# DLRM tower: MLP moved one slot later, chunk loops unrolled in Python, and a separate home for the last chunk's z

A Trainium2 kernel in raw Bass, reviewed for correctness before it was run.

## The reference

~~~python
import numpy as np
import jax
import jax.numpy as jnp
def _softmax(x, axis=-1):
    return jax.nn.softmax(x, axis=axis)
def _gelu(x):
    return jax.nn.gelu(x, approximate=True)
def _silu(x):
    return jax.nn.silu(x)
def _sigmoid(x):
    return jax.nn.sigmoid(x)
def _layernorm(x, axis=-1, eps=1e-05):
    m = jnp.mean(x, axis=axis, keepdims=True)
    v = jnp.var(x, axis=axis, keepdims=True)
    return (x - m) / jnp.sqrt(v + eps)
def _scatter_add(tgt, idx, src, axis=0):
    return tgt.at[idx].add(src)
def _segment_sum(src, seg, n):
    return jax.ops.segment_sum(src, seg, n)
kernel_name = 'mk_dlrm_tower_d1_rec_r8_2b71e3'
def setup_inputs(seed: int=0):
    np.random.seed(seed)
    _w = jnp.asarray
    def _rec_inputs():
        import jax
        import jax.numpy as jnp
        _tk = jax.random.key(seed)
        ids = jnp.stack([jax.random.randint(jax.random.fold_in(_tk, 200 + f), (2048,), 0, v, jnp.int32) for f, v in enumerate([1000, 1000, 125000, 1250, 1000, 12500, 12500, 12500, 1000, 1000, 1000, 12500, 1000, 1250, 12500, 12500, 1000, 1250, 12500, 1000, 12500, 1000, 12500, 1250, 1000, 1000])], axis=1)
        tbl_0 = 0.05 * jax.random.normal(jax.random.fold_in(_tk, 500 + 0), (1000, 128), jnp.float32)
        tbl_1 = 0.05 * jax.random.normal(jax.random.fold_in(_tk, 500 + 1), (1000, 128), jnp.float32)
        tbl_2 = 0.05 * jax.random.normal(jax.random.fold_in(_tk, 500 + 2), (125000, 128), jnp.float32)
        tbl_3 = 0.05 * jax.random.normal(jax.random.fold_in(_tk, 500 + 3), (1250, 128), jnp.float32)
        tbl_4 = 0.05 * jax.random.normal(jax.random.fold_in(_tk, 500 + 4), (1000, 128), jnp.float32)
        tbl_5 = 0.05 * jax.random.normal(jax.random.fold_in(_tk, 500 + 5), (12500, 128), jnp.float32)
        tbl_6 = 0.05 * jax.random.normal(jax.random.fold_in(_tk, 500 + 6), (12500, 128), jnp.float32)
        tbl_7 = 0.05 * jax.random.normal(jax.random.fold_in(_tk, 500 + 7), (12500, 128), jnp.float32)
        tbl_8 = 0.05 * jax.random.normal(jax.random.fold_in(_tk, 500 + 8), (1000, 128), jnp.float32)
        tbl_9 = 0.05 * jax.random.normal(jax.random.fold_in(_tk, 500 + 9), (1000, 128), jnp.float32)
        tbl_10 = 0.05 * jax.random.normal(jax.random.fold_in(_tk, 500 + 10), (1000, 128), jnp.float32)
        tbl_11 = 0.05 * jax.random.normal(jax.random.fold_in(_tk, 500 + 11), (12500, 128), jnp.float32)
        tbl_12 = 0.05 * jax.random.normal(jax.random.fold_in(_tk, 500 + 12), (1000, 128), jnp.float32)
        tbl_13 = 0.05 * jax.random.normal(jax.random.fold_in(_tk, 500 + 13), (1250, 128), jnp.float32)
        tbl_14 = 0.05 * jax.random.normal(jax.random.fold_in(_tk, 500 + 14), (12500, 128), jnp.float32)
        tbl_15 = 0.05 * jax.random.normal(jax.random.fold_in(_tk, 500 + 15), (12500, 128), jnp.float32)
        tbl_16 = 0.05 * jax.random.normal(jax.random.fold_in(_tk, 500 + 16), (1000, 128), jnp.float32)
        tbl_17 = 0.05 * jax.random.normal(jax.random.fold_in(_tk, 500 + 17), (1250, 128), jnp.float32)
        tbl_18 = 0.05 * jax.random.normal(jax.random.fold_in(_tk, 500 + 18), (12500, 128), jnp.float32)
        tbl_19 = 0.05 * jax.random.normal(jax.random.fold_in(_tk, 500 + 19), (1000, 128), jnp.float32)
        tbl_20 = 0.05 * jax.random.normal(jax.random.fold_in(_tk, 500 + 20), (12500, 128), jnp.float32)
        tbl_21 = 0.05 * jax.random.normal(jax.random.fold_in(_tk, 500 + 21), (1000, 128), jnp.float32)
        tbl_22 = 0.05 * jax.random.normal(jax.random.fold_in(_tk, 500 + 22), (12500, 128), jnp.float32)
        tbl_23 = 0.05 * jax.random.normal(jax.random.fold_in(_tk, 500 + 23), (1250, 128), jnp.float32)
        tbl_24 = 0.05 * jax.random.normal(jax.random.fold_in(_tk, 500 + 24), (1000, 128), jnp.float32)
        tbl_25 = 0.05 * jax.random.normal(jax.random.fold_in(_tk, 500 + 25), (1000, 128), jnp.float32)
        _rk = jax.random.fold_in(_tk, 7)
        r_dense_features = -0.000520686 + 1.00062 * jax.random.normal(jax.random.fold_in(_rk, 101), (2048, 128), jnp.float32)
        W_top1 = 0.0405887 * jax.random.normal(jax.random.fold_in(_tk, 801), (607, 512), jnp.float32)
        W_top2 = 0.0441942 * jax.random.normal(jax.random.fold_in(_tk, 802), (512, 256), jnp.float32)
        W_top3 = 0.0625 * jax.random.normal(jax.random.fold_in(_tk, 803), (256, 1), jnp.float32)
        b_top1 = jnp.zeros((512,), jnp.float32)
        b_top2 = jnp.zeros((256,), jnp.float32)
        return (r_dense_features, ids, tbl_0, tbl_1, tbl_2, tbl_3, tbl_4, tbl_5, tbl_6, tbl_7, tbl_8, tbl_9, tbl_10, tbl_11, tbl_12, tbl_13, tbl_14, tbl_15, tbl_16, tbl_17, tbl_18, tbl_19, tbl_20, tbl_21, tbl_22, tbl_23, tbl_24, tbl_25, W_top1, b_top1, W_top2, b_top2, W_top3)
    r_dense_features, ids, tbl_0, tbl_1, tbl_2, tbl_3, tbl_4, tbl_5, tbl_6, tbl_7, tbl_8, tbl_9, tbl_10, tbl_11, tbl_12, tbl_13, tbl_14, tbl_15, tbl_16, tbl_17, tbl_18, tbl_19, tbl_20, tbl_21, tbl_22, tbl_23, tbl_24, tbl_25, W_top1, b_top1, W_top2, b_top2, W_top3 = _rec_inputs()
    def _L0_rec_setup():
        import jax, jax.numpy as jnp
        import numpy as np
        B, F, D = (2048, 26, 128)
        key = jax.random.key(seed)
        k1, k2 = jax.random.split(key)
        dense_features = jax.random.normal(k1, (B, D), dtype=jnp.float32)
        sparse_values = jax.random.normal(k2, (B, F, D), dtype=jnp.float32)
        return {'dense_features': dense_features, 'sparse_values': sparse_values}
    _L0_rec_all = _L0_rec_setup()
    _L0_rec_in = {k: v for k, v in _L0_rec_all.items() if k in ()}
    del _L0_rec_all
    return {'r_dense_features': r_dense_features, 'ids': ids, 'tbl_0': tbl_0, 'tbl_1': tbl_1, 'tbl_2': tbl_2, 'tbl_3': tbl_3, 'tbl_4': tbl_4, 'tbl_5': tbl_5, 'tbl_6': tbl_6, 'tbl_7': tbl_7, 'tbl_8': tbl_8, 'tbl_9': tbl_9, 'tbl_10': tbl_10, 'tbl_11': tbl_11, 'tbl_12': tbl_12, 'tbl_13': tbl_13, 'tbl_14': tbl_14, 'tbl_15': tbl_15, 'tbl_16': tbl_16, 'tbl_17': tbl_17, 'tbl_18': tbl_18, 'tbl_19': tbl_19, 'tbl_20': tbl_20, 'tbl_21': tbl_21, 'tbl_22': tbl_22, 'tbl_23': tbl_23, 'tbl_24': tbl_24, 'tbl_25': tbl_25, 'W_top1': W_top1, 'b_top1': b_top1, 'W_top2': W_top2, 'b_top2': b_top2, 'W_top3': W_top3}
def reference(r_dense_features, ids, tbl_0, tbl_1, tbl_2, tbl_3, tbl_4, tbl_5, tbl_6, tbl_7, tbl_8, tbl_9, tbl_10, tbl_11, tbl_12, tbl_13, tbl_14, tbl_15, tbl_16, tbl_17, tbl_18, tbl_19, tbl_20, tbl_21, tbl_22, tbl_23, tbl_24, tbl_25, W_top1, b_top1, W_top2, b_top2, W_top3):
    import jax
    import jax.numpy as jnp
    def _L0_rec_ref(dense_features, sparse_values):
        import jax, jax.numpy as jnp
        import numpy as np
        B, F, D = (2048, 26, 128)
        sd = jnp.einsum('bfd,bd->bf', sparse_values, dense_features)
        ss = jnp.einsum('bfd,bgd->bfg', sparse_values, sparse_values)
        iu, ju = jnp.triu_indices(F, k=1)
        pairs = ss[:, iu, ju]
        return jnp.concatenate([dense_features, sd, pairs], axis=1)
    e = jnp.stack([tbl_0[ids[:, 0]], tbl_1[ids[:, 1]], tbl_2[ids[:, 2]], tbl_3[ids[:, 3]], tbl_4[ids[:, 4]], tbl_5[ids[:, 5]], tbl_6[ids[:, 6]], tbl_7[ids[:, 7]], tbl_8[ids[:, 8]], tbl_9[ids[:, 9]], tbl_10[ids[:, 10]], tbl_11[ids[:, 11]], tbl_12[ids[:, 12]], tbl_13[ids[:, 13]], tbl_14[ids[:, 14]], tbl_15[ids[:, 15]], tbl_16[ids[:, 16]], tbl_17[ids[:, 17]], tbl_18[ids[:, 18]], tbl_19[ids[:, 19]], tbl_20[ids[:, 20]], tbl_21[ids[:, 21]], tbl_22[ids[:, 22]], tbl_23[ids[:, 23]], tbl_24[ids[:, 24]], tbl_25[ids[:, 25]]], axis=1)
    z = _L0_rec_ref(r_dense_features, e)
    z = z.reshape(z.shape[0], -1)
    h = jnp.concatenate([z, r_dense_features], axis=1)
    h = jnp.maximum(h @ W_top1 + b_top1, 0.0)
    h = jnp.maximum(h @ W_top2 + b_top2, 0.0)
    y = h @ W_top3
    return y
_drawn_inputs = setup_inputs
def setup_inputs(seed=0):
    import zlib
    import numpy as np
    out = dict(_drawn_inputs(seed))
    spreads = {'b_top1': (0.0, 0.1), 'b_top2': (0.0, 0.1)}
    factors = {}
    for name, (base, spread) in spreads.items():
        noise = np.random.default_rng([zlib.crc32(name.encode()), seed]).standard_normal(out[name].shape)
        drawn = base * np.exp(spread * noise) if base else spread * noise
        out[name] = jnp.asarray(drawn.astype(out[name].dtype))
    for name, factor in factors.items():
        out[name] = (out[name] * factor).astype(out[name].dtype)
    return out
~~~

## The kernel before

This version passed the check below.

~~~python
import concourse.bass as bass
from concourse import mybir
from concourse.alu_op_type import AluOpType as ALU
from contextlib import ExitStack
B, F, D = 2048, 26, 128
ROWS = [1000, 1000, 125000, 1250, 1000, 12500, 12500, 12500, 1000, 1000, 1000, 12500, 1000,
        1250, 12500, 12500, 1000, 1250, 12500, 1000, 12500, 1000, 12500, 1250, 1000, 1000]
N1, N2 = 512, 256
P = 128
NF = F + 1
SMALL = min(ROWS)
LOOKUPS = (10, 9)
NO = max(LOOKUPS)
ONEHOT = [f for f in range(F) if ROWS[f] == SMALL][:NO]
GATHERED = [[f for f in range(F) if f not in ONEHOT[:k]] for k in LOOKUPS]
CH = 256
TILES = CH // P
NCH = B // CH
Q = 4
NI = NF
QS = CH // Q
PACK = 2
TILE = P // (Q // PACK)
UNITS = -(-max(len(fs) for fs in GATHERED) // 2)
NR = 2 * UNITS - 1
def units(fs):
    pairs = len(fs) - UNITS
    return [fs[2 * u:2 * u + 2] for u in range(pairs)] + [[f] for f in fs[2 * pairs:]]
UNIT = [units(fs) for fs in GATHERED]
RPP = 8
TP = SMALL // RPP
GPU = 8
GUNITS = QS // GPU
NJ = NF - 1
PAIRS = NF * (NF - 1) // 2
DIST = NF // 2
ZC = -(-PAIRS // P)
ZR = PAIRS // ZC
ZI = ZR // DIST
EARLY = 5
IDS = [[(0, 1), (1, EARLY), (EARLY, k)] for k in LOOKUPS]
LAYER2, LAYER3 = 4, 5
START = ("i0 s0 s1 i1 s2 l0 s3 l1 r0 i2 s4 l2 s5 l3 r1 s6 l4 s7 l5 r2 s8 l6 s9 l7 r3 j0 l8 j1 l9 r4 f "
         "n0 r5 n1 n2 r6 n3 n4 r7 j2 r8")
SLOT = ["d0 j0 d1 l5 d2 d3 r0 l6 d4 d5 l7 d6 d7 r1 j1 l8 l9 r2 n0 n1 r3 f n2 n3 r4 m0 m1 r5 n4 j2 m2 r6 m3 r7 m4 r8 m5",
        "d0 j0 d1 l5 d2 d3 r0 l6 d4 d5 l7 d6 d7 r1 j1 l8 r2 n0 n1 r3 f n2 n3 r4 n4 m0 r5 m1 j2 m2 r6 m3 r7 m4 r8 m5"]
SLOT_LAST = "d0 d1 l5 d2 d3 r0 l6 d4 d5 l7 d6 d7 r1 l8 r2 f r3 r4 m0 r5 m1 r6 m2 m3 r7 m4 m5 r8"
DOTS = "d0 d1 d2 d3 d4 d5 d6 d7"
MLP = "m0 m1 m2 m3 m4 m5"
WEIGHT_DMAS = ZC + 6
DMA = 16
def steps(order):
    return [(step[0], int(step[1:] or 0)) for step in order.split()]
def before(h, par):
    return sum(LOOKUPS) * h + sum(LOOKUPS[:par])
def following(h, par):
    return (h, 1) if par == 0 else (h + 1, 0)
def pair(row):
    i, d = divmod(row, DIST)
    if i == NF - 1:
        return NJ - DIST + d, NF - 1
    i, j = divmod(i * (NJ + 1) + d + 1, NJ)
    return min(i, j), max(i, j)
assert sorted(pair(row) for row in range(PAIRS)) == [(a, b) for a in range(NF) for b in range(a + 1, NF)]
Z_DMAS = ZC + 2
def dlrm_tower(nc, dense_t, dense_f, idx, ids_t, tables, w1, b1, w2, b2, w3, y):
    fp32, fp32r, i32, i16 = mybir.dt.float32, mybir.dt.float32r, mybir.dt.int32, mybir.dt.int16
    ACT = mybir.ActivationFunctionType
    dots_dram = nc.dram_tensor("dots_scratch", (2, NI * (NJ + 1), CH), fp32, kind="Internal").ap()
    ctx = ExitStack()
    with ctx:
        def sb(name, shape, dt):
            return ctx.enter_context(nc.sbuf_tensor(name, shape, dt))
        def ps(name, shape, dt):
            return ctx.enter_context(nc.psum_tensor(name, shape, dt))
        def sem(name):
            return ctx.enter_context(nc.semaphore(name))
        feat = sb("feat", [P, 2, CH, NF], fp32)
        table_hi = sb("table_hi", [P, NO, RPP * D], fp32r)
        table_lo = sb("table_lo", [P, NO, RPP * D], fp32r)
        onehot = sb("onehot", [P, 2, RPP, CH], fp32r)
        ids_bc = sb("ids_bc", [P, NO, CH], i16)
        rows = sb("rows", [P, NR, TILES, D], fp32)
        dense_sb = sb("dense_sb", [P, CH], fp32)
        idx_sb = sb("idx_sb", [P, 2, NR * TILES], i32)
        dots = sb("dots", [P, PACK * NJ * QS], fp32)
        zt = sb("zt", [P, ZC + 1, CH], fp32)
        w1_sb = sb("w1_sb", [P, ZC + 1, N1], fp32)
        w2_sb = sb("w2_sb", [P, N1 // P, N2], fp32)
        w3_sb = sb("w3_sb", [P, N2 // P], fp32)
        b1_sb = sb("b1_sb", [P, N1 // P], fp32)
        b2_sb = sb("b2_sb", [P, N2 // P], fp32)
        h1 = sb("h1", [P, N1 // P, CH], fp32)
        y_sb = sb("y_sb", [P, B // P], fp32)
        row_i = sb("row_i", [P, 1], i32)
        row_f = sb("row_f", [P, 1], fp32)
        ident = sb("ident", [P, P], fp32)
        diag = h1[:, 2, 0:P].bitcast(i32)
        w1_dense2 = h1[:, 0:2, :].rearrange("p a b -> p (a b)")
        def raw_table(u):
            if u == NO - 1:
                return zt[:].rearrange("p c b -> p (c b)")
            home, slot = (dots[:], u) if u < 3 else (feat[:, 1].rearrange("p b f -> p (b f)"), u - 3)
            return home[:, slot * RPP * D:(slot + 1) * RPP * D]
        tr_ps = ps("tr_ps", [P, 2, CH], fp32)
        oh_ps = ps("oh_ps", [P, 2, 512], fp32)
        dot_ps = ps("dot_ps", [P, 2, 512], fp32)
        mlp_ps = ps("mlp_ps", [P, 2, 512], fp32)
        def h2_half(x):
            return zt[:, x, :]
        def lookup_place(u):
            return u % 2
        def lookup_back(par, u):
            return 1 if par == 0 and u == 0 else 2
        def lookup_psum(u):
            return oh_ps[:, lookup_place(u), 0:CH]
        idx_loaded = [sem(f"idx_loaded{p}") for p in range(2)]
        ids_loaded = [sem(f"ids_loaded{j}") for j in range(len(IDS[0]))]
        rows_loaded = [sem(f"rows_loaded{u}") for u in range(UNITS)]
        dense_loaded = sem("dense_loaded")
        table_loaded = [sem(f"table_loaded{u}") for u in range(NO)]
        dense_out = sem("dense_out")
        weights_loaded = sem("weights_loaded")
        slot_free = sem("slot_free")
        iotas_made = sem("iotas_made")
        ids_shifted = sem("ids_shifted")
        row_f_made = sem("row_f_made")
        ident_made = sem("ident_made")
        hi_made = sem("hi_made")
        lo_made = sem("lo_made")
        w1_summed = sem("w1_summed")
        onehot_made = sem("onehot_made")
        transposed = sem("transposed")
        transposed_out = sem("transposed_out")
        looked_up = sem("looked_up")
        looked_up_out = sem("looked_up_out")
        dots_done = sem("dots_done")
        dots_out_act = sem("dots_out_act")
        dots_out_dve = sem("dots_out_dve")
        dots_stored = sem("dots_stored")
        z_loaded = sem("z_loaded")
        l1_done = sem("l1_done")
        h1_made = sem("h1_made")
        l2_done = sem("l2_done")
        h2_made = sem("h2_made")
        l3_done = sem("l3_done")
        y_made = sem("y_made")
        y_stored = sem("y_stored")
        def chunk(h, par):
            return 2 * h + par
        def feat_view(par, f0, nf, step):
            v = feat[:, par].rearrange("p b f -> p f b")
            return v[:, f0:f0 + step * (nf - 1) + 1:step]
        def dots_of(h, par):
            if isinstance(h, int) and chunk(h, par) == NCH - 1:
                return rows[:].rearrange("p f t d -> p (f t d)")[:, 0:PACK * NJ * QS]
            return dots[:]
        def dot_rows(t):
            return slice(TILE * t, TILE * t + PACK * NI)
        def dot_copy(h, par, v, t):
            dst = dots_of(h, par)[dot_rows(t)].rearrange("p (x g) -> p x g", g=QS)[:, :, v * GPU:(v + 1) * GPU]
            src = dot_ps[dot_rows(t), v % 2, 0:GPU * PACK * NJ].rearrange("p (g x) -> p x g", g=GPU)
            return dst, src
        block = ctx.enter_context(nc.Block())
        @block.sync
        def _(sp):
            def load_idx(h, par):
                sp.dma_start(idx_sb[:, par, :], idx[bass.ds(chunk(h, par), 1)].rearrange("a p x -> (a p) x")
                             ).then_inc(idx_loaded[par], DMA)
            def load_ids(h, par, j):
                a, b = IDS[par][j]
                src = ids_t[bass.ds(chunk(h, par), 1), a:b, :].rearrange("a f b -> a (f b)")
                sp.dma_start(ids_bc[:, a:b, :].rearrange("p f b -> p (f b)"),
                             src.broadcast_to([P, (b - a) * CH])).then_inc(ids_loaded[j], DMA)
            def load_dense(h, par):
                sp.dma_start(dense_sb[:], dense_f[bass.ds(chunk(h, par), 1)].rearrange("a p b -> (a p) b")
                             ).then_inc(dense_loaded, DMA)
            def load_table(u):
                raw = raw_table(u)
                src = tables[ONEHOT[u]].rearrange("(r c) d -> r (c d)", c=RPP)
                sp.dma_start(raw[0:120], src[0:120]).then_inc(table_loaded[u], DMA)
                sp.dma_start(raw[120:TP], src[120:TP]).then_inc(table_loaded[u], DMA)
            def next_dense(h, par):
                sp.wait_ge(dense_out, chunk(h, par) + 1)
                load_dense(*following(h, par))
            def late_ids(h, par):
                sp.wait_ge(onehot_made, before(h, par) + LOOKUPS[par])
                load_ids(*following(h, par), 2)
            def next_ids(h, par):
                late_ids(h, par)
                for j in range(2):
                    sp.wait_ge(onehot_made, before(*following(h, par)) + IDS[1 - par][j][1])
                    load_ids(h + 1, par, j)
            def next_idx(h, par):
                sp.wait_ge(transposed, (chunk(h, par) + 1) * UNITS)
                load_idx(h + 1, par)
            def make_z(h, par):
                n = chunk(h, par)
                sp.wait_ge(dots_out_act, GUNITS * (n + 1))
                sp.wait_ge(dots_out_dve, GUNITS * (n + 1))
                products = dots_dram[par, 0:NI * NJ, :].rearrange("(i j) b -> i j b", j=NJ)
                for q in range(Q):
                    row = TILE * (q // PACK) + NI * (q % PACK)
                    own = dots_of(h, par)[row:row + NI].rearrange("p (k j g) -> p k j g", k=PACK, j=NJ)
                    sp.dma_start(products[:, :, q * QS:(q + 1) * QS], own[:, q % PACK]).then_inc(dots_stored, DMA)
                if not (isinstance(n, int) and n == 0):
                    sp.wait_ge(l3_done, n)
                sp.dma_start(zt[:, ZC, :], dense_t[bass.ds(n, 1)].rearrange("a p b -> (a p) b")
                             ).then_inc(z_loaded, DMA)
                sp.wait_ge(dots_stored, Q * DMA * (n + 1))
                for c in range(ZC):
                    i0, m = c * ZI, min(ZI, NF - 1 - c * ZI)
                    runs = dots_dram[par, i0 * (NJ + 1) + 1:(i0 + m) * (NJ + 1) + 1, :]
                    sp.dma_start(zt[0:m * DIST, c, :],
                                 runs.rearrange("(i d) b -> i d b", d=NJ + 1)[:, 0:DIST, :]
                                 ).then_inc(z_loaded, DMA)
                sp.dma_start(zt[ZR - DIST:ZR, ZC - 1, :], dots_dram[par, NI * NJ - DIST:NI * NJ, :]
                             ).then_inc(z_loaded, DMA)
            load_idx(0, 0)
            load_ids(0, 0, 0)
            load_table(0)
            load_table(1)
            load_ids(0, 0, 1)
            for u in range(2, 5):
                load_table(u)
            load_ids(0, 0, 2)
            for u in range(5, NO):
                load_table(u)
            load_dense(0, 0)
            load_idx(0, 1)
            for j in range(2):
                sp.wait_ge(onehot_made, IDS[0][j][1])
                load_ids(0, 1, j)
            next_dense(0, 0)
            next_ids(0, 0)
            next_idx(0, 0)
            for c in range(ZC):
                sp.dma_start(w1_sb[0:ZR, c, :], w1[D + c * ZR:D + (c + 1) * ZR, :]).then_inc(weights_loaded, DMA)
            sp.dma_start(w1_sb[:, ZC, :], w1[0:D, :]).then_inc(weights_loaded, DMA)
            sp.wait_ge(ident_made, 1)
            sp.dma_start(w1_dense2, w1[D + PAIRS:, :]).then_inc(weights_loaded, DMA)
            sp.dma_start(w2_sb[:], w2.rearrange("(c p) n -> p c n", p=P)).then_inc(weights_loaded, DMA)
            sp.dma_start(w3_sb[:], w3).then_inc(weights_loaded, DMA)
            sp.dma_start(b1_sb[:], b1).then_inc(weights_loaded, DMA)
            sp.dma_start(b2_sb[:], b2).then_inc(weights_loaded, DMA)
            make_z(0, 0)
            next_dense(0, 1)
            next_ids(0, 1)
            next_idx(0, 1)
            with sp.Fori(1, NCH // 2 - 1) as h:
                make_z(h - 1, 1)
                next_dense(h, 0)
                next_ids(h, 0)
                next_idx(h, 0)
                make_z(h, 0)
                next_dense(h, 1)
                next_ids(h, 1)
                next_idx(h, 1)
            last = NCH // 2 - 1
            make_z(last - 1, 1)
            next_dense(last, 0)
            late_ids(last, 0)
            make_z(last, 0)
            make_z(last, 1)
            sp.wait_ge(y_made, NCH)
            sp.dma_start(y, y_sb[:]).then_inc(y_stored, DMA)
            sp.wait_ge(y_stored, DMA)
        @block.gpsimd
        def _(pool):
            nc.gpsimd.iota(row_i[:], [[1, 1]], base=0, channel_multiplier=-RPP)
            nc.gpsimd.iota(diag, [[1, P]], base=0, channel_multiplier=-1).then_inc(iotas_made, 1)
            def gathers(h, par):
                pool.wait_ge(idx_loaded[par], DMA * (h + 1))
                pool.sem_inc(slot_free, 1)
                for u in range(UNITS):
                    if not (isinstance(h, int) and h == 0 and par == 0):
                        pool.wait_ge(transposed, (chunk(h, par) - 1) * UNITS + u + 1)
                        pool.sem_inc(slot_free, 1)
                    for k in range(len(UNIT[par][u])):
                        g = 2 * u + k
                        for t in range(TILES):
                            nc.gpsimd.indirect_dma_start(
                                rows[:, g, t, :], None, tables[UNIT[par][u][k]],
                                bass.IndirectOffsetOnAxis(
                                    ap=idx_sb[:, par, g * TILES + t:g * TILES + t + 1], axis=0),
                            ).then_inc(rows_loaded[u], DMA)
            gathers(0, 0)
            gathers(0, 1)
            with pool.Fori(1, NCH // 2) as h:
                gathers(h, 0)
                gathers(h, 1)
        @block.scalar
        def _(act):
            def split_hi(u):
                act.wait_ge(table_loaded[u], 2 * DMA)
                nc.scalar.activation(table_hi[0:TP, u, :], raw_table(u)[0:TP], ACT.Copy).then_inc(hi_made, 1)
            def shift_ids(h, par, j):
                a, b = IDS[par][j]
                if isinstance(h, int) and h == 0 and par == 0 and j == 0:
                    act.wait_ge(row_f_made, 1)
                act.wait_ge(ids_loaded[j], DMA * (chunk(h, par) + 1))
                nc.scalar.activation(ids_bc[:, a:b, :], ids_bc[:, a:b, :], ACT.Identity,
                                     bias=row_f[:, 0:1]).then_inc(ids_shifted, 1)
            def dense_to_feat(h, par):
                act.wait_ge(dense_loaded, DMA * (chunk(h, par) + 1))
                nc.scalar.activation(feat_view(par, 0, 1, 1)[:, 0], dense_sb[:], ACT.Copy).then_inc(dense_out, 1)
            def transposed_to_feat(h, par, u):
                act.wait_ge(transposed, chunk(h, par) * UNITS + u + 1)
                fs = UNIT[par][u]
                m, step = len(fs), fs[-1] - fs[0]
                nc.scalar.activation(feat_view(par, fs[0] + 1, m, max(step, 1)),
                                     tr_ps[:, 0:m], ACT.Copy).then_inc(transposed_out, 1)
            def looked_up_to_feat(h, par, u):
                act.wait_ge(looked_up, before(h, par) + u + 1)
                nc.scalar.activation(feat_view(par, ONEHOT[u] + 1, 1, 1)[:, 0], lookup_psum(u),
                                     ACT.Copy).then_inc(looked_up_out, 1)
            def dots_to_sbuf(h, par, v):
                n = chunk(h, par)
                act.wait_ge(dots_done, n * GUNITS + v + 1)
                if v == 0 and not (isinstance(n, int) and n in (0, NCH - 1)):
                    act.wait_ge(dots_stored, Q * DMA * n)
                nc.scalar.activation(*dot_copy(h, par, v, 0), ACT.Copy).then_inc(dots_out_act, 1)
            def relu1(h, par, x):
                if isinstance(h, int) and h == 0 and par == 0 and x == 0:
                    act.wait_ge(weights_loaded, WEIGHT_DMAS * DMA)
                    act.wait_ge(w1_summed, 1)
                act.wait_ge(l1_done, chunk(h, par) * (N1 // P) + x + 1)
                nc.scalar.activation(h1[:, x, :], mlp_ps[:, x % 2, 0:CH], ACT.Relu,
                                     bias=b1_sb[:, x:x + 1]).then_inc(h1_made, 1)
            def relu2(h, par, x):
                act.wait_ge(l2_done, chunk(h, par) * (N2 // P) + x + 1)
                nc.scalar.activation(h2_half(x), mlp_ps[:, x, 0:CH], ACT.Relu,
                                     bias=b2_sb[:, x:x + 1]).then_inc(h2_made, 1)
            def output(h, par):
                n = chunk(h, par)
                act.wait_ge(l3_done, n + 1)
                nc.scalar.activation(y_sb[:, bass.ds(n * TILES, TILES)], mlp_ps[:, 0, 0:TILES],
                                     ACT.Copy).then_inc(y_made, 1)
            def mlp_step(h, par, step):
                if step < LAYER2:
                    relu1(h, par, step)
                if step == LAYER2:
                    for x in range(N2 // P):
                        relu2(h, par, x)
                if step == LAYER3:
                    output(h, par)
            def run(order, rows=None, done=None, after=None):
                for kind, x in steps(order):
                    if kind == "i":
                        shift_ids(*rows, x)
                    if kind == "j":
                        shift_ids(*after, x)
                    if kind == "d":
                        dots_to_sbuf(*done, x)
                    if kind == "r":
                        transposed_to_feat(*rows, x)
                    if kind == "f":
                        dense_to_feat(*rows)
                    if kind == "l":
                        looked_up_to_feat(*rows, x)
                    if kind == "n":
                        looked_up_to_feat(*after, x)
                    if kind == "s":
                        split_hi(x)
                    if kind == "m":
                        mlp_step(*done, x)
            act.wait_ge(iotas_made, 1)
            nc.scalar.activation(row_f[:], row_i[:], ACT.Copy).then_inc(row_f_made, 1)
            run(START, rows=(0, 0), after=(0, 1))
            run(SLOT[1], rows=(0, 1), done=(0, 0), after=(1, 0))
            with act.Fori(1, NCH // 2 - 1) as h:
                run(SLOT[0], rows=(h, 0), done=(h - 1, 1), after=(h, 1))
                run(SLOT[1], rows=(h, 1), done=(h, 0), after=(h + 1, 0))
            last = NCH // 2 - 1
            run(SLOT[0], rows=(last, 0), done=(last - 1, 1), after=(last, 1))
            run(SLOT_LAST, rows=(last, 1), done=(last, 0))
            run(DOTS, done=(last, 1))
            run(MLP, done=(last, 1))
        @block.vector
        def _(dve):
            dve.wait_ge(iotas_made, 1)
            nc.vector.tensor_scalar(ident[:], diag, 0.0, None, ALU.is_equal).then_inc(ident_made, 1)
            def split_lo(u):
                dve.wait_ge(hi_made, u + 1)
                nc.vector.tensor_tensor(table_lo[0:TP, u, :], raw_table(u)[0:TP],
                                        table_hi[0:TP, u, :].bitcast(fp32), ALU.subtract).then_inc(lo_made, 1)
            def make_onehot(h, par, u):
                starts = [a for a, b in IDS[par]]
                if u in starts:
                    dve.wait_ge(ids_shifted, chunk(h, par) * len(IDS[0]) + starts.index(u) + 1)
                if not (isinstance(h, int) and h == 0 and par == 0 and u < 2):
                    dve.wait_ge(looked_up, before(h, par) + u + 1 - lookup_back(par, u))
                for c in range(RPP):
                    last = nc.vector.tensor_scalar(onehot[0:TP, lookup_place(u), c, :],
                                                   ids_bc[0:TP, u, :], float(c), None, ALU.is_equal)
                last.then_inc(onehot_made, 1)
            def dots_to_sbuf(h, par, v):
                n = chunk(h, par)
                dve.wait_ge(dots_done, n * GUNITS + v + 1)
                if v == 0 and not (isinstance(n, int) and n in (0, NCH - 1)):
                    dve.wait_ge(dots_stored, Q * DMA * n)
                nc.vector.tensor_copy(*dot_copy(h, par, v, 1)).then_inc(dots_out_dve, 1)
            def slot(dot, cur=None, after=None):
                late = range(EARLY, LOOKUPS[cur[1]]) if cur else ()
                for u in late[:2]:
                    make_onehot(*cur, u)
                for v in range(GUNITS):
                    dots_to_sbuf(*dot, v)
                    if v % 2 and EARLY + 2 + v // 2 in late:
                        make_onehot(*cur, EARLY + 2 + v // 2)
                if isinstance(dot[0], int) and dot == (0, 0):
                    dve.wait_ge(weights_loaded, WEIGHT_DMAS * DMA)
                    nc.vector.tensor_tensor(w1_sb[:, ZC, :], w1_sb[:, ZC, :], w1_dense2,
                                            ALU.add).then_inc(w1_summed, 1)
                if after:
                    for u in range(EARLY):
                        make_onehot(*after, u)
            for u in range(LOOKUPS[0]):
                make_onehot(0, 0, u)
                split_lo(u)
            for u in range(EARLY):
                make_onehot(0, 1, u)
            slot(dot=(0, 0), cur=(0, 1), after=(1, 0))
            with dve.Fori(1, NCH // 2 - 1) as h:
                slot(dot=(h - 1, 1), cur=(h, 0), after=(h, 1))
                slot(dot=(h, 0), cur=(h, 1), after=(h + 1, 0))
            last = NCH // 2 - 1
            slot(dot=(last - 1, 1), cur=(last, 0), after=(last, 1))
            slot(dot=(last, 0), cur=(last, 1))
            slot(dot=(last, 1))
        @block.tensor
        def _(pe):
            def is_first(h, par, u=0):
                return isinstance(h, int) and h == 0 and par == 0 and u == 0
            def transposes(h, par, u):
                loads = [DMA * TILES * len(UNIT[p][u]) for p in range(2)]
                pe.wait_ge(rows_loaded[u], sum(loads) * h + sum(loads[:par + 1]))
                if is_first(h, par, u):
                    pe.wait_ge(ident_made, 1)
                else:
                    pe.wait_ge(transposed_out, chunk(h, par) * UNITS + u)
                for k in range(len(UNIT[par][u])):
                    for t in range(TILES):
                        last = nc.tensor.transpose(tr_ps[:, k, t * P:(t + 1) * P], rows[:, 2 * u + k, t, :], ident[:])
                last.then_inc(transposed, 1)
            def lookup(h, par, u):
                m = before(h, par) + u
                new_table = isinstance(h, int) and h == 0 and par == 0
                if new_table:
                    pe.wait_ge(hi_made, u + 1)
                pe.wait_ge(onehot_made, m + 1)
                if not (isinstance(m, int) and m < 2):
                    pe.wait_ge(looked_up_out, m + 1 - lookup_back(par, u))
                for part in (table_hi, table_lo):
                    if part is table_lo and new_table:
                        pe.wait_ge(lo_made, u + 1)
                    for c in range(RPP):
                        last = nc.tensor.matmul(lookup_psum(u), part[0:TP, u, c * D:(c + 1) * D],
                                                onehot[0:TP, lookup_place(u), c, :],
                                                start=(part is table_hi and c == 0),
                                                stop=(part is table_lo and c == RPP - 1))
                last.then_inc(looked_up, 1)
            def dot_products(h, par, v):
                n = chunk(h, par)
                if v == 0:
                    pe.wait_ge(transposed_out, UNITS * (n + 1))
                    pe.wait_ge(looked_up_out, before(h, par) + LOOKUPS[par])
                    pe.wait_ge(dense_out, n + 1)
                if not (isinstance(n, int) and n == 0 and v < 2):
                    pe.wait_ge(dots_out_act, n * GUNITS + v - 1)
                    pe.wait_ge(dots_out_dve, n * GUNITS + v - 1)
                for gi in range(GPU):
                    for t in range(Q // PACK):
                        b0 = Q * (v * GPU + gi) + PACK * t
                        batches = feat[:, par, b0:b0 + PACK, :]
                        last = nc.tensor.matmul(dot_ps[dot_rows(t), v % 2, gi * PACK * NJ:(gi + 1) * PACK * NJ],
                                                batches.rearrange("p q f -> p (q f)"),
                                                batches[:, :, 0:NJ],
                                                start=True, stop=True)
                last.then_inc(dots_done, 1)
            def layer1(h, par, x):
                n = chunk(h, par)
                first = isinstance(n, int) and n == 0
                if x == 0:
                    pe.wait_ge(z_loaded, DMA * Z_DMAS * (n + 1))
                    if first:
                        pe.wait_ge(weights_loaded, WEIGHT_DMAS * DMA)
                        pe.wait_ge(w1_summed, 1)
                    else:
                        pe.wait_ge(y_made, n)
                if x == 1 and not first:
                    pe.wait_ge(h2_made, n * (N2 // P))
                if x >= 2:
                    pe.wait_ge(h1_made, n * (N1 // P) + x - 1)
                for c in range(ZC + 1):
                    m = ZR if c < ZC else P
                    last = nc.tensor.matmul(mlp_ps[:, x % 2, 0:CH], w1_sb[0:m, c, x * P:(x + 1) * P],
                                            zt[0:m, c, :], start=(c == 0), stop=(c == ZC))
                last.then_inc(l1_done, 1)
            def layer2(h, par):
                n = chunk(h, par)
                for x in range(N2 // P):
                    for c in range(N1 // P):
                        if x == 0 and c in (0, N1 // P - 1):
                            pe.wait_ge(h1_made, (N1 // P) * (n + 1) - (c == 0))
                        last = nc.tensor.matmul(mlp_ps[:, x, 0:CH], w2_sb[:, c, x * P:(x + 1) * P],
                                                h1[:, c, :], start=(c == 0), stop=(c == N1 // P - 1))
                    last.then_inc(l2_done, 1)
            def layer3(h, par):
                pe.wait_ge(h2_made, (N2 // P) * (chunk(h, par) + 1))
                for t in range(TILES):
                    for c in range(N2 // P):
                        last = nc.tensor.matmul(mlp_ps[:, 0, t:t + 1], h2_half(c)[:, t * P:(t + 1) * P],
                                                w3_sb[:, c:c + 1], start=(c == 0), stop=(c == N2 // P - 1))
                last.then_inc(l3_done, 1)
            def mlp_step(h, par, step):
                if step < LAYER2:
                    layer1(h, par, step)
                if step == LAYER2:
                    layer2(h, par)
                if step == LAYER3:
                    layer3(h, par)
            def run(order, rows=None, done=None, after=None):
                for kind, x in steps(order):
                    if kind == "d":
                        dot_products(*done, x)
                    if kind == "r":
                        transposes(*rows, x)
                    if kind == "l":
                        lookup(*rows, x)
                    if kind == "n":
                        lookup(*after, x)
                    if kind == "m":
                        mlp_step(*done, x)
            run(START, rows=(0, 0), after=(0, 1))
            run(SLOT[1], rows=(0, 1), done=(0, 0), after=(1, 0))
            with pe.Fori(1, NCH // 2 - 1) as h:
                run(SLOT[0], rows=(h, 0), done=(h - 1, 1), after=(h, 1))
                run(SLOT[1], rows=(h, 1), done=(h, 0), after=(h + 1, 0))
            last = NCH // 2 - 1
            run(SLOT[0], rows=(last, 0), done=(last - 1, 1), after=(last, 1))
            run(SLOT_LAST, rows=(last, 1), done=(last, 0))
            run(DOTS, done=(last, 1))
            run(MLP, done=(last, 1))
def kernel(**inputs):
    import numpy as np
    import concourse.bacc as bacc
    from concourse.bass_utils import run_bass_kernel_spmd
    nc = bacc.Bacc("TRN2", target_bir_lowering=False, num_devices=1)
    ids = np.ascontiguousarray(inputs["ids"])
    dense = np.asarray(inputs["r_dense_features"])
    ids16 = ids.view(np.int16).reshape(B, F, -1)[:, :, 0]
    def grouped(a):
        return a.reshape(Q, QS, -1).transpose(1, 0, 2).reshape(CH, -1)
    idx = np.zeros((NCH, P, NR, TILES), ids.dtype)
    for n in range(NCH):
        for u, fs in enumerate(UNIT[n % 2]):
            unit_ids = grouped(ids[n * CH:(n + 1) * CH, fs]).reshape(TILES, P, len(fs))
            idx[n, :, 2 * u:2 * u + len(fs)] = unit_ids.transpose(1, 2, 0)
    place = {ab: row for row, ab in enumerate((a, b) for a in range(NF) for b in range(a + 1, NF))}
    order = np.r_[0:D, [D + place[pair(row)] for row in range(PAIRS)], D + PAIRS:2 * D + PAIRS]
    arrays = {
        "dense_t": dense.reshape(NCH, CH, D).transpose(0, 2, 1),
        "idx": idx.reshape(NCH, P, NR * TILES),
        "dense_f": np.stack([grouped(dense[n * CH:(n + 1) * CH]).T for n in range(NCH)]),
        "ids_t": np.stack([grouped(ids16[n * CH:(n + 1) * CH, ONEHOT]).T for n in range(NCH)]),
    }
    for f in range(F):
        arrays[f"tbl_{f}"] = inputs[f"tbl_{f}"]
    arrays["W_top1"], arrays["W_top2"] = np.asarray(inputs["W_top1"])[order], inputs["W_top2"]
    for name in ("b_top1", "b_top2", "W_top3"):
        arrays[name] = np.asarray(inputs[name]).reshape(-1, P).T
    arrays = {name: np.ascontiguousarray(a) for name, a in arrays.items()}
    aps = {name: nc.dram_tensor(name + "_dram", a.shape, mybir.dt.from_np(a.dtype), kind="ExternalInput").ap()
           for name, a in arrays.items()}
    y = nc.dram_tensor("y_dram", (P, B // P), mybir.dt.float32, kind="ExternalOutput").ap()
    dlrm_tower(nc, aps["dense_t"], aps["dense_f"], aps["idx"], aps["ids_t"], [aps[f"tbl_{f}"] for f in range(F)],
               aps["W_top1"], aps["b_top1"], aps["W_top2"], aps["b_top2"], aps["W_top3"], y)
    r = run_bass_kernel_spmd(nc, [{name + "_dram": a for name, a in arrays.items()}], core_ids=[0])
    return r.results[0]["y_dram"].T.reshape(B, 1)
~~~

## The change

The MLP of each chunk now runs two slots after its rows instead of one, at the head of a slot. The tensor and scalar engines then no longer stall on the DRAM round trip that builds z. All chunk loops become plain Python loops, so slots can differ and every chunk number is known at build time. The last chunk's z and h2 live in the freed `feat[:, 0]`, so its loads need not wait for the previous chunk's MLP to release `zt`.

~~~diff
--- before.py
+++ after.py
@@ -41,11 +41,12 @@
 IDS = [[(0, 1), (1, EARLY), (EARLY, k)] for k in LOOKUPS]
 LAYER2, LAYER3 = 4, 5
 START = ("i0 s0 s1 i1 s2 l0 s3 l1 r0 i2 s4 l2 s5 l3 r1 s6 l4 s7 l5 r2 s8 l6 s9 l7 r3 j0 l8 j1 l9 r4 f "
          "n0 r5 n1 n2 r6 n3 n4 r7 j2 r8")
-SLOT = ["d0 j0 d1 l5 d2 d3 r0 l6 d4 d5 l7 d6 d7 r1 j1 l8 l9 r2 n0 n1 r3 f n2 n3 r4 m0 m1 r5 n4 j2 m2 r6 m3 r7 m4 r8 m5",
-        "d0 j0 d1 l5 d2 d3 r0 l6 d4 d5 l7 d6 d7 r1 j1 l8 r2 n0 n1 r3 f n2 n3 r4 n4 m0 r5 m1 j2 m2 r6 m3 r7 m4 r8 m5"]
-SLOT_LAST = "d0 d1 l5 d2 d3 r0 l6 d4 d5 l7 d6 d7 r1 l8 r2 f r3 r4 m0 r5 m1 r6 m2 m3 r7 m4 m5 r8"
+SLOT1 = "d0 j0 d1 l5 d2 d3 r0 l6 d4 d5 l7 d6 d7 r1 j1 l8 r2 f n0 n1 r3 n2 r4 n3 r5 n4 r6 r7 j2 r8"
+SLOT = ["m0 j0 m1 r0 m2 m3 r1 m4 d0 d1 m5 d2 d3 l5 r2 d4 d5 l6 d6 d7 l7 r3 j1 l8 l9 r4 f n0 n1 r5 n2 r6 n3 j2 r7 n4 r8",
+        "m0 j0 m1 r0 m2 m3 r1 m4 d0 d1 m5 d2 d3 l5 r2 d4 d5 l6 d6 d7 l7 r3 j1 l8 r4 f n0 n1 r5 n2 r6 n3 j2 r7 n4 r8"]
+SLOT_LAST = "m0 m1 r0 m2 m3 r1 m4 d0 d1 m5 d2 d3 l5 r2 d4 d5 l6 d6 d7 l7 r3 l8 r4 f r5 r6 r7 r8"
 DOTS = "d0 d1 d2 d3 d4 d5 d6 d7"
 MLP = "m0 m1 m2 m3 m4 m5"
 WEIGHT_DMAS = ZC + 6
 DMA = 16
@@ -105,10 +106,15 @@
         tr_ps = ps("tr_ps", [P, 2, CH], fp32)
         oh_ps = ps("oh_ps", [P, 2, 512], fp32)
         dot_ps = ps("dot_ps", [P, 2, 512], fp32)
         mlp_ps = ps("mlp_ps", [P, 2, 512], fp32)
-        def h2_half(x):
-            return zt[:, x, :]
+        def z_of(h, par):
+            if chunk(h, par) == NCH - 1:
+                spare = feat[:, 0].rearrange("p b f -> p (b f)")[:, 0:(ZC + 1) * CH]
+                return spare.rearrange("p (c b) -> p c b", b=CH)
+            return zt[:]
+        def h2_half(h, par, x):
+            return z_of(h, par)[:, x, :]
         def lookup_place(u):
             return u % 2
         def lookup_back(par, u):
             return 1 if par == 0 and u == 0 else 2
@@ -195,27 +201,28 @@
                 sp.wait_ge(transposed, (chunk(h, par) + 1) * UNITS)
                 load_idx(h + 1, par)
             def make_z(h, par):
                 n = chunk(h, par)
+                z = z_of(h, par)
                 sp.wait_ge(dots_out_act, GUNITS * (n + 1))
                 sp.wait_ge(dots_out_dve, GUNITS * (n + 1))
                 products = dots_dram[par, 0:NI * NJ, :].rearrange("(i j) b -> i j b", j=NJ)
                 for q in range(Q):
                     row = TILE * (q // PACK) + NI * (q % PACK)
                     own = dots_of(h, par)[row:row + NI].rearrange("p (k j g) -> p k j g", k=PACK, j=NJ)
                     sp.dma_start(products[:, :, q * QS:(q + 1) * QS], own[:, q % PACK]).then_inc(dots_stored, DMA)
-                if not (isinstance(n, int) and n == 0):
+                if 0 < n < NCH - 1:
                     sp.wait_ge(l3_done, n)
-                sp.dma_start(zt[:, ZC, :], dense_t[bass.ds(n, 1)].rearrange("a p b -> (a p) b")
+                sp.dma_start(z[:, ZC, :], dense_t[bass.ds(n, 1)].rearrange("a p b -> (a p) b")
                              ).then_inc(z_loaded, DMA)
                 sp.wait_ge(dots_stored, Q * DMA * (n + 1))
                 for c in range(ZC):
                     i0, m = c * ZI, min(ZI, NF - 1 - c * ZI)
                     runs = dots_dram[par, i0 * (NJ + 1) + 1:(i0 + m) * (NJ + 1) + 1, :]
-                    sp.dma_start(zt[0:m * DIST, c, :],
+                    sp.dma_start(z[0:m * DIST, c, :],
                                  runs.rearrange("(i d) b -> i d b", d=NJ + 1)[:, 0:DIST, :]
                                  ).then_inc(z_loaded, DMA)
-                sp.dma_start(zt[ZR - DIST:ZR, ZC - 1, :], dots_dram[par, NI * NJ - DIST:NI * NJ, :]
+                sp.dma_start(z[ZR - DIST:ZR, ZC - 1, :], dots_dram[par, NI * NJ - DIST:NI * NJ, :]
                              ).then_inc(z_loaded, DMA)
             load_idx(0, 0)
             load_ids(0, 0, 0)
             load_table(0)
@@ -246,9 +253,9 @@
             make_z(0, 0)
             next_dense(0, 1)
             next_ids(0, 1)
             next_idx(0, 1)
-            with sp.Fori(1, NCH // 2 - 1) as h:
+            for h in range(1, NCH // 2 - 1):
                 make_z(h - 1, 1)
                 next_dense(h, 0)
                 next_ids(h, 0)
                 next_idx(h, 0)
@@ -285,9 +292,9 @@
                                     ap=idx_sb[:, par, g * TILES + t:g * TILES + t + 1], axis=0),
                             ).then_inc(rows_loaded[u], DMA)
             gathers(0, 0)
             gathers(0, 1)
-            with pool.Fori(1, NCH // 2) as h:
+            for h in range(1, NCH // 2):
                 gathers(h, 0)
                 gathers(h, 1)
         @block.scalar
         def _(act):
@@ -328,9 +335,9 @@
                 nc.scalar.activation(h1[:, x, :], mlp_ps[:, x % 2, 0:CH], ACT.Relu,
                                      bias=b1_sb[:, x:x + 1]).then_inc(h1_made, 1)
             def relu2(h, par, x):
                 act.wait_ge(l2_done, chunk(h, par) * (N2 // P) + x + 1)
-                nc.scalar.activation(h2_half(x), mlp_ps[:, x, 0:CH], ACT.Relu,
+                nc.scalar.activation(h2_half(h, par, x), mlp_ps[:, x, 0:CH], ACT.Relu,
                                      bias=b2_sb[:, x:x + 1]).then_inc(h2_made, 1)
             def output(h, par):
                 n = chunk(h, par)
                 act.wait_ge(l3_done, n + 1)
@@ -343,9 +350,9 @@
                     for x in range(N2 // P):
                         relu2(h, par, x)
                 if step == LAYER3:
                     output(h, par)
-            def run(order, rows=None, done=None, after=None):
+            def run(order, rows=None, done=None, after=None, old=None):
                 for kind, x in steps(order):
                     if kind == "i":
                         shift_ids(*rows, x)
                     if kind == "j":
@@ -362,21 +369,22 @@
                         looked_up_to_feat(*after, x)
                     if kind == "s":
                         split_hi(x)
                     if kind == "m":
-                        mlp_step(*done, x)
+                        mlp_step(*old, x)
             act.wait_ge(iotas_made, 1)
             nc.scalar.activation(row_f[:], row_i[:], ACT.Copy).then_inc(row_f_made, 1)
             run(START, rows=(0, 0), after=(0, 1))
-            run(SLOT[1], rows=(0, 1), done=(0, 0), after=(1, 0))
-            with act.Fori(1, NCH // 2 - 1) as h:
-                run(SLOT[0], rows=(h, 0), done=(h - 1, 1), after=(h, 1))
-                run(SLOT[1], rows=(h, 1), done=(h, 0), after=(h + 1, 0))
+            run(SLOT1, rows=(0, 1), done=(0, 0), after=(1, 0))
+            for h in range(1, NCH // 2):
+                run(SLOT[0], rows=(h, 0), done=(h - 1, 1), after=(h, 1), old=(h - 1, 0))
+                if h < NCH // 2 - 1:
+                    run(SLOT[1], rows=(h, 1), done=(h, 0), after=(h + 1, 0), old=(h - 1, 1))
             last = NCH // 2 - 1
-            run(SLOT[0], rows=(last, 0), done=(last - 1, 1), after=(last, 1))
-            run(SLOT_LAST, rows=(last, 1), done=(last, 0))
+            run(SLOT_LAST, rows=(last, 1), done=(last, 0), old=(last - 1, 1))
             run(DOTS, done=(last, 1))
-            run(MLP, done=(last, 1))
+            run(MLP, old=(last, 0))
+            run(MLP, old=(last, 1))
         @block.vector
         def _(dve):
             dve.wait_ge(iotas_made, 1)
             nc.vector.tensor_scalar(ident[:], diag, 0.0, None, ALU.is_equal).then_inc(ident_made, 1)
@@ -405,10 +413,10 @@
                 for u in late[:2]:
                     make_onehot(*cur, u)
                 for v in range(GUNITS):
                     dots_to_sbuf(*dot, v)
-                    if v % 2 and EARLY + 2 + v // 2 in late:
-                        make_onehot(*cur, EARLY + 2 + v // 2)
+                    if v in (3, 5, 7) and EARLY + v // 2 + 1 in late:
+                        make_onehot(*cur, EARLY + v // 2 + 1)
                 if isinstance(dot[0], int) and dot == (0, 0):
                     dve.wait_ge(weights_loaded, WEIGHT_DMAS * DMA)
                     nc.vector.tensor_tensor(w1_sb[:, ZC, :], w1_sb[:, ZC, :], w1_dense2,
                                             ALU.add).then_inc(w1_summed, 1)
@@ -420,9 +428,9 @@
                 split_lo(u)
             for u in range(EARLY):
                 make_onehot(0, 1, u)
             slot(dot=(0, 0), cur=(0, 1), after=(1, 0))
-            with dve.Fori(1, NCH // 2 - 1) as h:
+            for h in range(1, NCH // 2 - 1):
                 slot(dot=(h - 1, 1), cur=(h, 0), after=(h, 1))
                 slot(dot=(h, 0), cur=(h, 1), after=(h + 1, 0))
             last = NCH // 2 - 1
             slot(dot=(last - 1, 1), cur=(last, 0), after=(last, 1))
@@ -494,9 +502,9 @@
                     pe.wait_ge(h1_made, n * (N1 // P) + x - 1)
                 for c in range(ZC + 1):
                     m = ZR if c < ZC else P
                     last = nc.tensor.matmul(mlp_ps[:, x % 2, 0:CH], w1_sb[0:m, c, x * P:(x + 1) * P],
-                                            zt[0:m, c, :], start=(c == 0), stop=(c == ZC))
+                                            z_of(h, par)[0:m, c, :], start=(c == 0), stop=(c == ZC))
                 last.then_inc(l1_done, 1)
             def layer2(h, par):
                 n = chunk(h, par)
                 for x in range(N2 // P):
@@ -509,9 +517,9 @@
             def layer3(h, par):
                 pe.wait_ge(h2_made, (N2 // P) * (chunk(h, par) + 1))
                 for t in range(TILES):
                     for c in range(N2 // P):
-                        last = nc.tensor.matmul(mlp_ps[:, 0, t:t + 1], h2_half(c)[:, t * P:(t + 1) * P],
+                        last = nc.tensor.matmul(mlp_ps[:, 0, t:t + 1], h2_half(h, par, c)[:, t * P:(t + 1) * P],
                                                 w3_sb[:, c:c + 1], start=(c == 0), stop=(c == N2 // P - 1))
                 last.then_inc(l3_done, 1)
             def mlp_step(h, par, step):
                 if step < LAYER2:
@@ -519,9 +527,9 @@
                 if step == LAYER2:
                     layer2(h, par)
                 if step == LAYER3:
                     layer3(h, par)
-            def run(order, rows=None, done=None, after=None):
+            def run(order, rows=None, done=None, after=None, old=None):
                 for kind, x in steps(order):
                     if kind == "d":
                         dot_products(*done, x)
                     if kind == "r":
@@ -530,19 +538,20 @@
                         lookup(*rows, x)
                     if kind == "n":
                         lookup(*after, x)
                     if kind == "m":
-                        mlp_step(*done, x)
+                        mlp_step(*old, x)
             run(START, rows=(0, 0), after=(0, 1))
-            run(SLOT[1], rows=(0, 1), done=(0, 0), after=(1, 0))
-            with pe.Fori(1, NCH // 2 - 1) as h:
-                run(SLOT[0], rows=(h, 0), done=(h - 1, 1), after=(h, 1))
-                run(SLOT[1], rows=(h, 1), done=(h, 0), after=(h + 1, 0))
+            run(SLOT1, rows=(0, 1), done=(0, 0), after=(1, 0))
+            for h in range(1, NCH // 2):
+                run(SLOT[0], rows=(h, 0), done=(h - 1, 1), after=(h, 1), old=(h - 1, 0))
+                if h < NCH // 2 - 1:
+                    run(SLOT[1], rows=(h, 1), done=(h, 0), after=(h + 1, 0), old=(h - 1, 1))
             last = NCH // 2 - 1
-            run(SLOT[0], rows=(last, 0), done=(last - 1, 1), after=(last, 1))
-            run(SLOT_LAST, rows=(last, 1), done=(last, 0))
+            run(SLOT_LAST, rows=(last, 1), done=(last, 0), old=(last - 1, 1))
             run(DOTS, done=(last, 1))
-            run(MLP, done=(last, 1))
+            run(MLP, old=(last, 0))
+            run(MLP, old=(last, 1))
 def kernel(**inputs):
     import numpy as np
     import concourse.bacc as bacc
     from concourse.bass_utils import run_bass_kernel_spmd
~~~

## The check

The check is the build for the chip, then a run in the instruction-level simulator with its race detector on. The run must end, and the outputs must be finite and agree with the reference within bounds. The ways it can end:

A. it passes
B. a data race: two accesses to the same memory (SBUF, PSUM or DRAM) that nothing orders, a PSUM bank conflict among them
C. a semaphore race: a wait that different increments can meet, or an increment or clear that is not ordered with a wait and can change what the wait sees
D. deadlock or hang: instructions wait on each other for ever, whether the build finds the cycle, the simulator stops, or the run times out
E. NaN or inf turns up in an output or on the way
F. wrong values: finite, but they differ from the reference by more than the check allows
G. a read of memory that was never written or still holds another tile's data, or an access out of bounds
H. the build refuses the kernel: no space, an operand or instruction that the hardware rules do not allow, or a check of the builder such as low-precision accumulation
I. the chip stops the program with an error

## The review, before the run

Eight chunks n = 0..7. In slot n the PE and ACT run MLP(n-2), dots(n-1), rows(n) and early lookups (n+1).

**Checked and found safe**
- Step strings: each slot holds r0-r8, f and the right l steps, plus j0-j2, n0-n4, d0-d7 and m0-m5 where due. `SLOT1` has no m. The tail runs MLP(6), then MLP(7).
- One-hots: v = 3, 5, 7 give u = 7, 8, 9, waiting on lookups 5, 6, 7. In `SLOT` the PE issues l5 after d3, l6 after d5 and l7 after d7, so no cycle arises. In `SLOT1` they come earlier.
- SP order: j2 of slot k needs `late_ids(k)`, which follows `make_z(k-1)` and `next_dense(k)`. Those need d7, m5 and f of slot k, all before j2. No deadlock found.
- `feat` reuse: r0(n) follows dots(n-2) in PE order, and n0 for chunk n+1 follows d7 of chunk n-1.
- `zt`: for n = 1..6, `sp.wait_ge(l3_done, n)` orders z(n) after layer3(n-1) read h2.
- `dots_dram[par]`: the stores of chunk n follow the l3 wait in `make_z(n-1)`, which proves chunk n-2's z was loaded. For n = 7 that is `l3_done >= 6`, so chunk 5 is finished.
- `feat[:, 0]` as z(7): 1024 of 6912 elements. `dots_out_act >= 64` follows every dot product of chunk 6 and every ACT write there, so the memory is free.
- `dots`, and `rows` as chunk 7's dots: the `dots_stored` and `transposed_out` waits still cover both.
- `mlp_ps`, `h1`: the `y_made`, `h2_made` and `h1_made` thresholds are per chunk, and MLPs still run in chunk order.
- `w1_dense2` in `h1`: relu1(0,0,0) still waits on `w1_summed`.
- `z_of` and `0 < n < NCH - 1` need Python ints, and all their callers are now unrolled.
- Layouts and arithmetic are unchanged.

**Least trusted: `z_loaded` across chunks 6 and 7**

All chunks share this semaphore, with five DMAs of 16 each. `layer1(n)` waits with `pe.wait_ge(z_loaded, DMA * Z_DMAS * (n + 1))`: 560 for chunk 6 and 640 for chunk 7.

The l3 wait in `make_z(n)` did two jobs. It freed `zt`, and it proved that the PE had passed its `z_loaded` wait for chunk n-1 before chunk n's DMAs could count. The new home in `feat` replaces only the first job. For n = 7 the wait is gone.

What SP waits on before the first z load of chunk 7 is `dots_out_act >= 64`, `dots_out_dve >= 64` and its earlier waits. The PE now runs `run(DOTS, done=(last, 1))` before `run(MLP, old=(last, 0))`. Reaching 64 dot copies therefore says nothing about the wait at 560, which comes later in the PE stream. SP never waits on `z_loaded` itself.

So the dense load of chunk 7 can add 16 while one of chunk 6's five loads is still in flight: 480 + 4·16 + 16 = 560. `layer1(6)` could then start on an incomplete `zt`. The Trainium skill's page on DMA bandwidth and descriptors says completions are not FIFO per issuing engine, and warns of this same miscount when two DMAs in flight share one semaphore.

In simulated time chunk 6's loads probably land much earlier, so the values would likely be right. The order is still unproved. Elsewhere the kernel avoids this pattern with one semaphore per table, id group, index parity and row unit. A second `z_loaded` for chunk 7 would close the gap.

A detector that treats same-queue DMAs as ordered, or looks only at observed timing, would let it pass. It might also report the unproved `zt` read as a data race.

A 20%, B 9%, C 63%, D 3%, E 1%, F 1%, G 1%, H 1%, I 1%

Forecast: C

## The result

The version failed with a semaphore race.

~~~text
SemaphoreRace: SP (I-252) increments semaphore 144:z_loaded from 560 to 576 and is not ordered after PE (I-5883)'s wait for it >= 560, which can be met by SP (I-240) (incremented it to 496), SP (I-242) (incremented it to 512), SP (I-243) (incremented it to 528), SP (I-244) (incremented it to 544), SP (I-245) (incremented it to 560) and also by SP (I-242) (incremented it to 512), SP (I-243) (incremented it to 528), SP (I-244) (incremented it to 544), SP (I-245) (incremented it to 560) and this update: on hardware the wait may pass after either.
~~~

## The repair

A later version passed the same check. Against the failing version:

~~~diff
--- before.py
+++ after.py
@@ -145,6 +145,7 @@
         dots_out_dve = sem("dots_out_dve")
         dots_stored = sem("dots_stored")
         z_loaded = sem("z_loaded")
+        last_z_loaded = sem("last_z_loaded")
         l1_done = sem("l1_done")
         h1_made = sem("h1_made")
         l2_done = sem("l2_done")
@@ -203,6 +204,7 @@
             def make_z(h, par):
                 n = chunk(h, par)
                 z = z_of(h, par)
+                loaded = z_loaded if n < NCH - 1 else last_z_loaded
                 sp.wait_ge(dots_out_act, GUNITS * (n + 1))
                 sp.wait_ge(dots_out_dve, GUNITS * (n + 1))
                 products = dots_dram[par, 0:NI * NJ, :].rearrange("(i j) b -> i j b", j=NJ)
@@ -213,16 +215,16 @@
                 if 0 < n < NCH - 1:
                     sp.wait_ge(l3_done, n)
                 sp.dma_start(z[:, ZC, :], dense_t[bass.ds(n, 1)].rearrange("a p b -> (a p) b")
-                             ).then_inc(z_loaded, DMA)
+                             ).then_inc(loaded, DMA)
                 sp.wait_ge(dots_stored, Q * DMA * (n + 1))
                 for c in range(ZC):
                     i0, m = c * ZI, min(ZI, NF - 1 - c * ZI)
                     runs = dots_dram[par, i0 * (NJ + 1) + 1:(i0 + m) * (NJ + 1) + 1, :]
                     sp.dma_start(z[0:m * DIST, c, :],
                                  runs.rearrange("(i d) b -> i d b", d=NJ + 1)[:, 0:DIST, :]
-                                 ).then_inc(z_loaded, DMA)
+                                 ).then_inc(loaded, DMA)
                 sp.dma_start(z[ZR - DIST:ZR, ZC - 1, :], dots_dram[par, NI * NJ - DIST:NI * NJ, :]
-                             ).then_inc(z_loaded, DMA)
+                             ).then_inc(loaded, DMA)
             load_idx(0, 0)
             load_ids(0, 0, 0)
             load_table(0)
@@ -490,7 +492,10 @@
                 n = chunk(h, par)
                 first = isinstance(n, int) and n == 0
                 if x == 0:
-                    pe.wait_ge(z_loaded, DMA * Z_DMAS * (n + 1))
+                    if n < NCH - 1:
+                        pe.wait_ge(z_loaded, DMA * Z_DMAS * (n + 1))
+                    else:
+                        pe.wait_ge(last_z_loaded, DMA * Z_DMAS)
                     if first:
                         pe.wait_ge(weights_loaded, WEIGHT_DMAS * DMA)
                         pe.wait_ge(w1_summed, 1)
~~~

## Which parts matter

Each of these was run through the same check:

- only the part of the repair at lines 148 to 148 (from `l1_done = sem("l1_done")`) of the failing version: failed with a semaphore race, as before
- the repair without its part at lines 216 to 216 (from `).then_inc(z_loaded, DMA)`) of the failing version: failed with a semaphore race, as before
- the repair without its part at lines 223 to 225 (from `).then_inc(z_loaded, DMA)`) of the failing version: failed with a semaphore race, as before
- the repair without its part at lines 493 to 493 (from `pe.wait_ge(z_loaded, DMA * Z_DMAS * (n + 1))`) of the failing version: deadlocked ("DeadlockException: Deadlock detected! / simulate(): machine quiescent with 12 timeline(s) still parked — deadlock: /   core 0 I-1819: parked on SemWait { wait: SyncWait { sync_type: semaphore, id: 146, ant_name: Some("l1_done"), wait_mode: sem_ge_imm, wait_value: Some(29), wait_reg: None }, receive_overhead_ns: 8 }")

## Why

**The fault.** All chunks count their z loads on one semaphore, `z_loaded`. `PAIRS` is 351, so `ZC` is 3 and `Z_DMAS` is 5. Each chunk therefore adds 5 · 16 = 80. The PE waits in `layer1` with `pe.wait_ge(z_loaded, DMA * Z_DMAS * (n + 1))`, which is 560 for chunk 6.

Such a count can mislead when chunk n's loads can increment before the PE has passed its wait for chunk n-1 and while a load of chunk n-1 may still be in flight. Before the change, `sp.wait_ge(l3_done, n)` ruled that out for every n above 0, by ordering chunk n's loads after that PE wait. `layer3` of chunk n-1 follows `layer1` of chunk n-1 in the PE's stream, so SP learned that the wait had been passed.

The change replaced the guard with `if 0 < n < NCH - 1:`, which drops the wait for n = 7. The buffer argument for this holds, because chunk 7's z goes to `feat[:, 0]` and not to `zt`. The semaphore, however, is still shared.

SP's remaining waits do not restore the order. `dots_out_act` and `dots_out_dve` at 64 need chunk 7's dot products. The PE issues those in `run(DOTS, done=(last, 1))`, ahead of `run(MLP, old=(last, 0))`, where the wait for 560 stands. SP can therefore pass while the PE has not yet reached that wait.

**The message.** The five increments from 480 to 560, I-240 and I-242 to I-245, fit chunk 6's loads. I-252, from 560 to 576, fits chunk 7's dense load, the first after them. The tool names two sets that meet 560: all five, or the last four plus I-252. In the second set I-240 is missing, so the wait could pass with one of chunk 6's loads not landed. In the simulated run the five arrived first. The objection is to the missing order, and the message shows no wrong value.

**The repair.** Chunk 7 gets `last_z_loaded`. `z_loaded` now ends at 560, so only chunk 6's own loads can complete that count. `last_z_loaded` receives 80 and is waited on at 80. This is a cure: it keeps the early loads and removes the ambiguity.

The parts act together:
- The declaration alone changes nothing; the race remained.
- With only the dense load, or only the four pair-row loads, left on `z_loaded`, the race remained. Each of these can still fill the count of 560 early.
- With the loads moved but the PE's wait unchanged, the run deadlocked. The PE would wait for `z_loaded` at 640, which no DMA raises above 560. That wait stands before the matmuls that increment `l1_done`. The printed waiter wants `l1_done` at 29 = 7·4 + 0 + 1, which is `relu1` for chunk 7, x = 0, so ACT waits for the PE.

The repair leaves the new slot orders, the unrolled loops, `z_of` and the one-hot placement alone. They pass with the repair in place, although the order that puts DOTS before MLP(6) is part of why nothing else covers the gap.

Putting `sp.wait_ge(l3_done, n)` back for n = 7 should also restore the order, at the price of delaying chunk 7's loads until chunk 6's MLP ends (not run).

**Not settled.** No run shows whether chunk 6's loads could really be that late, or whether the failing version would have given right values if let run on.

## On a chip

It could do harm: `layer1` of chunk 6 could start on an incomplete `zt` and give wrong values with no error. The Trainium skill's DMA page says that completions are not FIFO per issuing engine, and that two DMAs in flight on one semaphore can satisfy a wait early. It would need a chunk 6 load still in flight after all of chunk 7's dot products were copied out, and no run shows that happening.

## The review in hindsight

The review named the letter and the cause. The deciding step was "The l3 wait in `make_z(n)` did two jobs": it separated freeing `zt` from proving that the PE had passed its previous `z_loaded` wait, then asked which job the new home in `feat` replaced.

It then tested the substitute order. It placed `run(DOTS, done=(last, 1))` before `run(MLP, old=(last, 0))` in the PE stream and saw that 64 dot copies prove nothing about the wait at 560. Its sum 480 + 4·16 + 16 = 560 is the second set in the tool's message, and the second semaphore it proposed is the repair that passed.

Its remark that simulated timing would probably be benign also fits: the message shows the five chunk 6 increments arriving first. No real flaw shows.

## What to carry to other kernels

When a change gives a buffer a second home and drops the wait that guarded its reuse, list everything else that wait ordered, above all the semaphore shared by the old and the new loads. For a cumulative semaphore, check that each batch's increments are ordered after the consumer has passed its wait for the previous batch, or after all of the previous batch's increments. If they are not, and a load of the previous batch may still be in flight, restore the order, or give the batch its own semaphore and move every increment and the wait together. Here partial moves left the race or deadlocked.
